# A change to a kernel

A Trainium2 kernel in raw Bass. Each change is traced through the code before it is run; then its result is given, and at the end why.

## The inputs

From the reference program:

~~~python
kernel_name = 'mk_gnn_ffn_d2_gnn_r16_4bb171'
~~~

The reference program's inputs, by name, type and shape:

~~~text
x: float32 [6250, 256]
src: int32 [100000]
dst: int32 [100000]
edge_attr_4: float32 [100000, 4]
edge_weight: float32 [100000]
L0_gnn_W1: float32 [256, 512]
L0_gnn_b1: float32 [512]
L0_gnn_W2: float32 [512, 256]
L0_gnn_b2: float32 [256]
L0_ffn_router_w: float32 [8, 256]
L0_ffn_w1: float32 [8, 256, 256]
L0_ffn_b1: float32 [8, 256]
L0_ffn_w2: float32 [8, 256, 256]
L0_ffn_b2: float32 [8, 256]
L1_gnn_mlp_w: float32 [5, 512, 256]
L1_gnn_mlp_b: float32 [5, 256]
L1_gnn_ew1: float32 [5, 1, 128]
L1_gnn_ew2: float32 [5, 3, 128]
L1_gnn_bn_g: float32 [5, 256]
L1_gnn_bn_b: float32 [5, 256]
L1_ffn_W_gat: float32 [256, 16]
L1_ffn_att_src: float32 [4, 4]
L1_ffn_att_dst: float32 [4, 4]
L1_ffn_b_gat: float32 [16]
L1_ffn_ln_gamma: float32 [16]
L1_ffn_ln_beta: float32 [16]
L1_ffn_W1: float32 [4, 256, 512]
L1_ffn_b1: float32 [4, 512]
L1_ffn_W2: float32 [4, 512, 256]
L1_ffn_b2: float32 [4, 256]
L1_ffn_edge_index: int32 [2, 65536]
~~~

## The kernel

This version passes the check below. Parts that the changes do not touch are left out, as marked.

~~~python
from contextlib import ExitStack
import concourse.bass as bass
from concourse import mybir
F32 = mybir.dt.float32
I32 = mybir.dt.int32
BF16 = mybir.dt.bfloat16
F16 = mybir.dt.float16
F32R = mybir.dt.float32r
ALU = mybir.AluOpType
ACT = mybir.ActivationFunctionType
AX = mybir.AxisListType
ds = bass.ds
P = 128
# ... lines 14 to 25 left out
NG = NT // GT
# ... lines 27 to 29 left out
S = 4
SU = S * U
AHEAD = SU - U
V = 8
LAYERS = 5
HEADS, XD = 4, 4
HX = HEADS * XD
# ... lines 37 to 40 left out
START = 1
TW = D + 4
AW = HEADS + HX
# ... lines 44 to 49 left out
NC2 = chunks_of(E2)
# ... lines 51 to 53 left out
RA, RC, RD = 3, 6, 2
HW_N, HG = 20, 2
# ... lines 56 to 59 left out
LQ = -(-(-(-(E1 - HW_N * E1 // NT) // P) + 1) // SU) * SU
# ... lines 61 to 63 left out
NQ = LQ + HQ
LP = -(-(LQ + NT - 1) // SU) * SU
# ... lines 66 to 85 left out
    def __call__(self, ins, wait=True):
# ... lines 87 to 90 left out
def hold(eng):
    eng.nop(nofuse=True)
# ... lines 93 to 108 left out
class Sort:
    def __init__(self, sp, sh, T, nchunks, key, rec, row, cw, one, cuts=(), keys=NT, win=None):
        parts, self.one, self.keys = P, one, keys
        self.sh, self.parts, self.T, self.nchunks = sh, parts, T, nchunks
# ... lines 113 to 125 left out
        self.after = sp.sb("after", [lanes, nchunks])
        self.sums = sp.ps("sums", [P, 512])
        self.earlier, self.all = self.sums[:, 0:keys], self.sums[:, apart:apart + keys]
# ... lines 129 to 133 left out
        self.link, self.summed, self.turned = sp.sem("link"), sp.sem("summed"), sp.sem("turned")
        self.after_done, self.winsum, self.rows_done = sp.sem("after_done"), sp.sem("winsum"), sp.sem("rows_done")
        self.part_done = sp.sem("part_done")
    def dve(self, nc, dve):
        sh, parts = self.sh, self.parts
# ... lines 139 to 147 left out
        before, keys = link.n, self.keys
        found = [m.bitcast(BF16)[:, 0:self.T] for m in self.mask]
        def counted(w, j):
            dve.wait_ge(self.link, START + before + w - 1)
            nc.vector.tensor_scalar(found[j], self.by16, sh.wincol[0:parts, ds(w, 1)], 0.0, ALU.is_equal, ALU.add,
                                    accum_out=self.count[:, ds(w, 1)]).then_inc(self.link, 1)
# ... lines 154 to 175 left out
    def _tables(self, nc, dve, link):
        sh = self.sh
        dve.wait_ge(self.turned, START + 1)
# ... lines 179 to 187 left out
        sh, parts, n_t, before = self.sh, self.parts, t1 - t0, link.n
# ... lines 189 to 228 left out
        sh, parts = self.sh, self.parts
# ... lines 230 to 233 left out
    def _tables_pe(self, nc, pe):
        sh = self.sh
        pe.wait_ge(self.ends_done, START + 1)
        nc.tensor.matmul(self.endps, self.ends[0:1, 1:NT + 1], sh.ones[0:1, 0:1], start=True,
                         stop=True).then_inc(self.turned, 1)
# ... lines 239 to 243 left out
class PackedSort(Sort):
# ... lines 245 to 264 left out
        self.total, self.before = sp.sb("total", [P, 1]), self.sums[:, self.spare + 8:self.spare + 9]
# ... lines 266 to 272 left out
        sh, row = self.sh, slice(PAIR_ROW, PAIR_ROW + 1)
# ... lines 274 to 310 left out
    def _tables(self, nc, dve, link):
        sh, keys, row = self.sh, self.keys, slice(PAIR_ROW, PAIR_ROW + 1)
        ends = self.ends[:, 1:keys + 1]
        last, cut, begin = (self.marks[:, n, :] for n in range(3))
# ... lines 315 to 333 left out
        dve.wait_ge(self.turned, START + 6)
# ... lines 335 to 377 left out
        nc.tensor.matmul(self.before, self.sh.below, self.total, start=True, stop=True).then_inc(self.ranked, 1)
        super().pe(nc, pe)
    def _tables_pe(self, nc, pe):
        sh = self.sh
        pe.wait_ge(self.marked, START + 1)
        for n, (k0, k1, *_) in enumerate(self.PARTS):
            for m in range(3):
                at = self.spare + n * 3 + m
                nc.tensor.matmul(self.sums[0:k1 - k0, at:at + 1], self.marks[0:1, m, k0:k1], sh.ones[0:1, 0:1],
                                 start=True, stop=True).then_inc(self.turned, 1)
        pe.wait_ge(self.after_done, START + 1)
        for step in range(2):
            if step:
                pe.wait_ge(self.rows_done, START + step)
# ... lines 392 to 448 left out
    def __init__(self, sp, sh, g, edges, cw, agg, agge=None, place=True, by=None):
        self.by = by
        self.sh, self.g, self.edges, self.cw, self.agg, self.agge = sh, g, edges, cw, agg, agge
        self.hot = [sp.sb(f"hot{s}", [P, U, P]) for s in range(S)] if place else None
        self.turns = g.turns
        self.hot_ready = sp.sem("hot_ready")
        self.bank = [sp.ps(f"bank{u}", [P, 512]) for u in range(U)]
# ... lines 456 to 515 left out
class PairAggregate(Aggregate):
# ... lines 517 to 543 left out
    def _matrices(self, nc, dve, l, i, s, edge_terms):
        dve.wait_ge(self.g.used, START + pairs_before(l) + i * SU + s * U)
        hold(dve)
        if edge_terms:
            windows = windows_of(nc, mybir.EngineType.DVE, self.cw, i * SU + s * U, U)
# ... lines 549 to 576 left out
    def act(self, nc, act, l, edge_terms, zero, before_set, after_set):
        for i in range(0, self.turns_in(l)):
            it = pairs_before(l) // SU + i
            land = numbers_of(nc, mybir.EngineType.Activation, self.land, i * S, S, NQ // U)
            for s in range(S):
# ... lines 582 to 586 left out
                for u, slot in enumerate(slots):
                    nc.scalar.copy(near[:, u, :], self.flat[:, ds(slot * TW, TW)]).then_inc(self.copied, 1)
# ... lines 589 to 596 left out
    def sp(self, nc, sp, l, edge_terms):
# ... lines 598 to 605 left out
        def give(i, s, done):
            sp.wait_ge(self.attr_made, done + START)
            hold(sp)
            sp.dma_start(self.raw[:, s * U:(s + 1) * U, :],
                         self.listed[:, ds(i * SU + s * U, U), :]).then_inc(self.raw_here[s], 16)
# ... lines 611 to 626 left out
class Blocks:
# ... lines 628 to 631 left out
        self.sh, self.table = sh, table
        self.windows, self.end = tables[:, PAIR_KEY:PAIR_KEY + HP], tables[:, PAIR_END:PAIR_END + HK]
# ... lines 634 to 639 left out
        self.bank = sp.ps("bank", [P, 2 * self.APART])
# ... lines 641 to 665 left out
    def pe(self, nc, pe):
        for n in range(0, HP, 4):
            for k, w in enumerate(numbers_of(nc, mybir.EngineType.PE, self.windows, n, 4, HK - 1)):
# ... lines 669 to 672 left out
                for b in range(0, GCODES, 512):
                    m = min(512, GCODES - b)
                    ins = nc.tensor.matmul(self.bank[:, ds((w & 1) * self.APART + b, m)], self.src_hot[j],
                                           self.cell_hot[j][:, b:b + m], start=False, stop=True,
                                           skip_group_check=True)
                ins.then_inc(self.paired, 1)
    def act(self, nc, act):
        act.wait_ge(self.zeroed, START + 1)
        act.wait_ge(self.ready, START + 1)
        for w in range(HK):
# ... lines 683 to 691 left out
            nc.scalar.copy(self.kept[w % 2], self.half(w % 2)).then_inc(self.taken, 1)
# ... lines 693 to 703 left out
class Dense:
# ... lines 705 to 707 left out
    QUARTERS, SLOTS, RING = 4, 3, 4
    PER = HW_N // QUARTERS
    LOADS = GROUPS * QUARTERS
    OWN_LAST = (NP // HW - 1) * 5 // 4
    LOAD, SPLIT, BLOCKS, FIRST, LAG = OWN_LAST + 3, OWN_LAST + 8, OWN_LAST + 14, OWN_LAST + 16, 2
    SETS = LP // U - FIRST
    CHUNKS = GROUPS * HW_N
    TABLE, SLOT, CHUNK = HW_N * 2 * D, SPAN * PER * P // 2, SPAN * P
    def __init__(self, sp, sh, rows, table, blocks, banks, at_of):
        tables = rows[PAIR_ROW:PAIR_ROW + 1, :].bitcast(I32)
        self.sh, self.table, self.blocks, self.bank = sh, table, blocks, banks
# ... lines 719 to 731 left out
        self.widened, self.spent = sp.sem("dense_widened"), sp.sem("dense_spent")
# ... lines 733 to 739 left out
    def load_table(self, nc, act, l, k0, n):
        windows = numbers_of(nc, mybir.EngineType.Activation, self.at, k0, n, NT - 1)
        for k, w in enumerate(windows):
            act.dma_start(self.halves[:, k0 + k, 1, :].bitcast(F32),
                          self.table[ds(w * P, P), 0:D]).then_inc(self.fresh_here, 16)
# ... lines 745 to 762 left out
    def widen(self, nc, act, l, i, s):
# ... lines 764 to 766 left out
        for c in self.of_set(k):
# ... lines 768 to 776 left out
            if at >= self.RING:
                act.wait_ge(self.spent, START + at - self.RING + 1)
            nc.scalar.copy(self.chunk[at % self.RING][:, 0:n * P].rearrange("p (w c) -> p w c", w=n),
                           self.slot[load % self.SLOTS][:, 0:n, m * P:(m + 1) * P]).then_inc(self.widened, 1)
    def pe(self, nc, pe, l, i, s):
# ... lines 782 to 784 left out
        for c in self.of_set(k):
# ... lines 786 to 797 left out
            ins.then_inc(self.spent, 1)
    def dve(self, nc, dve, l, i, s, settled):
# ... lines 800 to 813 left out
        for g in groups:
            n, at = self.width(g) * P, g * self.SPAN * P
            dve.wait_ge(self.spent, START + d * self.CHUNKS + (g + 1) * HW_N)
# ... lines 817 to 826 left out
class Grow:
    HB1, HB2, PRES, SLOTS1, SLOTS2, HIDS = 4, 2, 3, 3, 4, 4
    LEAD, COST1, COST2 = 64, 5.0, 1.76
    def __init__(self, sp, sh, spare, room, x0, both, x2, first, router, mixture):
        self.sh, self.tok, self.x0, self.both, self.x2 = sh, sh.agg, x0, both, x2
        self.first, self.router, self.mixture = first, router, mixture
        self.w1, self.w2 = sp.sb("w1", [P, XB, FB, self.HB2 * P]), sp.sb("w2", [P, XB * self.HB2, D])
# ... lines 834 to 866 left out
        self.xn_done, self.turned, self.kept = sp.sem("xn_done"), sp.sem("turned"), sp.sem("kept")
# ... lines 868 to 871 left out
    def sp(self, nc, sp):
        w1, b1, w2, b2 = self.first
        sp.dma_start(self.v1, w1.rearrange("(f p) h -> p f h", p=P)).then_inc(self.first_here, 16)
# ... lines 875 to 883 left out
        w1, b1, w2, b2 = self.mixture
# ... lines 885 to 887 left out
        for e in range(XB):
            sp.dma_start(self.w1[:, e], w1[e].rearrange("(f p) h -> p f h", p=P)).then_inc(self.expert_here[e], 16)
# ... lines 890 to 914 left out
    def pe(self, nc, pe):
        sh = self.sh
# ... lines 917 to 935 left out
        def turn(n):
# ... lines 937 to 942 left out
            ins.then_inc(self.turned, 1)
# ... lines 944 to 1024 left out
    def act(self, nc, act):
# ... lines 1026 to 1037 left out
        def keep(n):
            act.wait_ge(self.turned, START + n + 1)
# ... lines 1040 to 1102 left out
    def _normalise(self, nc, dve, k, x):
# ... lines 1104 to 1106 left out
        dve.wait_ge(self.turned, START + k * GT)
# ... lines 1108 to 1111 left out
    def dve(self, nc, dve):
# ... lines 1113 to 1152 left out
        for g in range(NG):
            acc, before = self.acc2[g % 3], self.acc2[(g - 1) % 3]
# ... lines 1155 to 1178 left out
class LastFfn:
# ... lines 1180 to 1183 left out
        self.acc, self.old = tiles[0:2], [tiles[2 + 2 * n:4 + 2 * n] for n in range(len(parts))]
        self.w1, self.w2 = sp.sb("w1", [P, FB, HB * P]), sp.sb("w2", [P, HB, D])
# ... lines 1186 to 1193 left out
    def sp_load(self, nc, sp):
        w1, b1, w2, b2 = self.d
        sp.dma_start(self.w1, w1.rearrange("(f p) h -> p f h", p=P)).then_inc(self.loaded, 16)
# ... lines 1197 to 1199 left out
    def sp(self, nc, sp):
        rows = self.out.shape[0] - (NG - 1) * GW
        whole, rest = rows // P, rows % P
        def load(g):
# ... lines 1204 to 1206 left out
            sp.dma_start(self.acc[j], group_rows(self.base, g)).then_inc(self.here[j], 16)
# ... lines 1208 to 1211 left out
        for g in range(NG - 1):
            sp.wait_ge(self.y_used, START + (g + 1) * GT)
            sp.dma_start(group_rows(self.out, g), self.acc[g % 2]).then_inc(self.stored[g % 2], 16)
# ... lines 1215 to 1218 left out
        sp.dma_start(self.out[at:at + whole * P, :].rearrange("(t p) d -> p t d", p=P),
                     self.acc[j][:, 0:whole, :]).then_inc(self.stored[j], 16)
        if rest:
            sp.dma_start(self.out[at + whole * P:at + rows, :],
                         self.acc[j][0:rest, whole, :]).then_inc(self.stored[j], 16)
        for k in range(2):
            sp.wait_ge(self.stored[k], (len(range(k, NG, 2)) + (1 if rest and k == j else 0)) * 16)
    def pe(self, nc, pe):
        HB = self.HB
# ... lines 1228 to 1265 left out
    def dve(self, nc, dve):
        terms = len(self.parts) + 1
        dve.wait_ge(self.loaded, 4 * 16)
        for g in range(NG):
            acc = self.acc[g % 2]
# ... lines 1271 to 1287 left out
class Norm:
    def __init__(self, sp, sh, src, normed=None, both=None, tok=None, head=None, head_out=None, add=None,
                 summed=None, depth=2):
        self.sh, self.src, self.normed, self.both, self.tok = sh, src, normed, both, tok
        self.head, self.head_out, self.add, self.summed = head, head_out, add, summed
# ... lines 1293 to 1301 left out
        self.turned, self.xn_done, self.out_done = sp.sem("turned"), sp.sem("xn_done"), sp.sem("out_done")
# ... lines 1303 to 1321 left out
    def sp(self, nc, sp):
# ... lines 1323 to 1344 left out
        def group(g, j, i, last):
            if self.depth == 2 and not last:
                load_next(g, j)
            store(g, j)
            if self.depth == 1 and not last:
                load_next(g, j)
# ... lines 1351 to 1353 left out
    PER = 3
    def dve(self, nc, dve):
        def group(g, j, i, last):
            x = self.x[j % self.depth]
            link = Chain(dve, self.link, g * self.PER)
            dve.wait_ge(self.here[j % self.depth], (i if self.depth == 2 else g) * 16 + 16)
            if self.add is not None:
                for t in range(GT):
                    dve.wait_ge(self.add_turned, START + g * GT + t + 1)
                    nc.vector.tensor_tensor(x[:, t, :], x[:, t, :], self.turn[t % 2][:, 0:D],
                                            ALU.add).then_inc(self.added[t % 2], 1)
                dve.wait_ge(self.added[0], START + (g + 1) * 4)
                dve.wait_ge(self.added[1], START + (g + 1) * 3)
            for t in range(GT):
                ins = nc.vector.bn_stats(self.stats[:, t, :], x[:, t, :])
            link(ins)
            hold(dve)
            for t in range(GT):
                ins = nc.vector.bn_aggr(self.mv[:, t, :], self.stats[:, t, :])
            link(ins)
            nc.vector.tensor_scalar(self.rstd, self.mv[:, :, 1], LN_EPS, None, ALU.add).then_inc(self.var_done, 1)
            dve.wait_ge(self.root_done, START + g + 1)
            link(nc.vector.reciprocal(self.rstd, self.rstd))
            if self.normed is not None or self.both is not None:
                dve.wait_ge(self.stored, START + g * (16 * self.stores))
            if self.tok is not None:
                dve.wait_ge(self.turned, START + g * GT)
            for t in range(GT):
                ins = nc.vector.tensor_scalar(self.xn[:, t, :], x[:, t, :], self.mv[:, t, 0:1],
                                              self.rstd[:, t:t + 1], ALU.subtract, ALU.mult)
                ins.then_inc(self.xn_done, 1)
            dve.wait_ge(self.xn_done, START + (g + 1) * GT)
            if self.both is not None:
                nc.vector.tensor_tensor(self.sum, x, self.xn, ALU.add).then_inc(self.out_done, 1)
            else:
                nc.vector.sem_inc(self.out_done, 1)
            if self.head is not None:
                dve.wait_ge(self.head_done, START + (g + 1) * GT)
                nc.vector.tensor_copy(self.head_out[:, ds(g * GT, GT), :],
                                      self.prod[:, 0:GT * 64].rearrange("p (t m) -> p t m", t=GT)[:, :, 0:self.M]
                                      ).then_inc(self.head_used, 1)
        self.groups(dve, group)
    def pe(self, nc, pe):
        if self.add is None and self.tok is None:
            return
        for g in range(0, NG):
# ... lines 1400 to 1416 left out
            for t in range(GT):
# ... lines 1418 to 1423 left out
                ins.then_inc(self.turned, 1)
# ... lines 1425 to 1428 left out
    def act(self, nc, act):
        for g in range(0, NG):
# ... lines 1431 to 1438 left out
            for t in range(GT if self.tok is not None else 0):
                j = t % 2
                act.wait_ge(self.turned, START + g * GT + t + 1)
                if self.head is not None:
                    act.wait_ge(self.head_done, START + g * GT)
                    nc.scalar.copy(self.slot[:, t, :], self.turn[2 + j][:, 0:D]).then_inc(self.slotted, 1)
                nc.scalar.copy(self.tok[:, :, ds((g * GT + t) * P, P)],
                               self.turn[2 + j][:, 0:D].rearrange("p (f n) -> p f n", f=FB)).then_inc(self.copied[j], 1)
class Degree:
    COLS = 16
    STEPS = -(-E1T // COLS)
    def __init__(self, sp, sh, win, rec, out):
        self.sh, self.win, self.rec, self.place, self.out = sh, win, rec, rec[:, :, 1], out
# ... lines 1452 to 1456 left out
        bank = sp.ps("bank", [P, 512])
# ... lines 1458 to 1461 left out
        self.dinv_done, self.turned = sp.sem("dinv_done"), sp.sem("turned")
# ... lines 1463 to 1465 left out
    def dve_end(self, nc, dve):
        sh = self.sh
        dve.wait_ge(self.counted, START + self.STEPS)
# ... lines 1469 to 1476 left out
        dve.wait_ge(self.turned, START + 1)
# ... lines 1478 to 1485 left out
    def pe_end(self, nc, pe):
        pe.wait_ge(self.dinv_done, START + 1)
        nc.tensor.transpose(self.col, self.dinv, self.sh.ident[0:NT, 0:NT]).then_inc(self.turned, 1)
# ... lines 1489 to 1536 left out
class Layers:
# ... lines 1538 to 1543 left out
        self.sh, self.scat, self.given, self.table = sh, scat, given, table
# ... lines 1545 to 1553 left out
        self.a.hot = [hots[:, s * U * P:(s + 1) * U * P].rearrange("p (u n) -> p u n", u=U) for s in range(S)]
# ... lines 1555 to 1596 left out
        sh = self.sh
# ... lines 1598 to 1655 left out
    def pe(self, nc, pe):
        sh = self.sh
# ... lines 1658 to 1676 left out
        def own(l, m):
            pe.wait_ge(self.own_added, START + self.own_base(l) + m)
            hold(pe)
            for o in range(FB):
                for kk in range(FB):
                    ins = nc.tensor.matmul(self.own[:, o, 0:HW], self.w[:, kk, o * P:(o + 1) * P],
                                           sh.h[:, kk, ds(m * HW, HW)], start=(kk == 0),
                                           stop=(l == 0 and kk == FB - 1))
                if l:
                    ins = nc.tensor.matmul(self.own[:, o, 0:HW], self.ewm[:, o * P:(o + 1) * P],
                                           self.agge[:, ds(m * HW, HW)], start=False, stop=True)
# ... lines 1688 to 1697 left out
        for l in range(LAYERS):
# ... lines 1699 to 1701 left out
            for i in range(self.a.turns_in(l)):
                for s in range(S):
                    self.a.pe_set(nc, pe, l, i, s, l == 0)
                    m = self.own_at(l, i, s)
                    if m is not None:
# ... lines 1707 to 1717 left out
    def dve(self, nc, dve):
        sh = self.sh
# ... lines 1720 to 1742 left out
        def add_own(at, m):
            dve.wait_ge(self.own_done, START + at + m + 1)
            hold(dve)
            here = sh.agg[:, :, ds(m * HW, HW)]
# ... lines 1747 to 1754 left out
        def after_set(l, i, s):
# ... lines 1756 to 1758 left out
            if m is not None:
# ... lines 1760 to 1805 left out
class Shares:
    def __init__(self, sp, v, E, all_first, share, tiles=None):
        self.v, self.E, self.all_first, self.share = v, E, all_first, share
        if tiles is None:
            tiles = [sp.sb(n, [P, NT, E]) for n in ("rank", "cmp", "ex")] + [sp.sb(n, [P, NT]) for n in ("most", "total")]
        self.rank, self.cmp, self.ex, self.most, self.total = tiles
        self.low_done, self.ex_done = sp.sem("gate_low"), sp.sem("gate_ex")
    def dve(self, nc, dve, link):
# ... lines 1814 to 1817 left out
        dve.wait_ge(self.ex_done, START + 1)
# ... lines 1819 to 1828 left out
    def act(self, nc, act):
        act.wait_ge(self.low_done, START + 1)
        nc.scalar.activation(self.ex, self.ex, ACT.Exp).then_inc(self.ex_done, 1)
class Tail:
    EARLY, ALL = 2, 3
    HB = 4
    SETS = NC2 // U
    PER = SETS // NG
# ... lines 1837 to 1852 stand in the diff
        self.keep = room[:, self.HB * GW:(self.HB + FB) * GW].rearrange("p (t d) -> p t d", t=GT)
        self.rows = [sp.sb(f"rows{s}", [P, U, GAW]) for s in range(S)]
        self.att = sp.sb("att", [P, 5, HX])
        self.row = sp.sb("row", [P, NT, GAW])
        self.prod = sp.sb("prod", [P, NT, HX])
        self.node = sp.sb("node", [P, NT, 2 * HEADS])
        self.top, self.low = sp.sb("top", [P, NT, HEADS]), sp.sb("low", [P, NT, HEADS])
        self.sums = sp.sb("sums", [P, NT, AW])
        self.cold = [sp.sb(f"cold{j}", [P, U, P], BF16) for j in range(2)]
        self.off = sp.sb("off", [P, HEADS, P], BF16)
        self.R = U * TRI
        self.spreads = [sp.sb(f"spreads{j}", [self.R, HEADS, P], BF16) for j in range(2)]
# ... lines 1865 to 1872 stand in the diff
        early = room[0:3, self.HB * GW:(self.HB + FB) * GW]
        self.b2q = early.bitcast(BF16)[:, 0:self.ALL * 3 * D].rearrange("p (e q d) -> p e q d", e=self.ALL, q=3)
        self.b2r = flat[0:3, NC2 * AW:NC2 * AW + self.ALL * D].rearrange("p (e d) -> p e d", e=self.ALL)
        self.b2s = sp.sb("b2s", [3, self.ALL, D], BF16)
        self.red = [sp.sb(f"red{h}", [P, U, HEADS]) for h in range(2)]
        self.target = sp.sb("target", [P, V, 2 * HEADS])
        self.z, self.z2 = sp.sb("z", [P, V, HEADS]), sp.sb("z2", [P, V, HEADS])
        self.pay, self.pay_rest = [sp.sb(f"pay{h}", [P, V, AW]) for h in range(2)], sp.sb("pay_rest", [P, V, AW])
        self.pay3 = [sp.sb(f"pay3_{h}", [P, 3, V, AW], BF16) for h in range(2)]
        self.node3 = sp.sb("node3", [P, NT, 3, 2 * HEADS], BF16)
        self.acc = sp.ps("acc", [P, 1024])
        self.bank = [sp.ps("bank", [P, 512]), self.acc[:, 0:512]]
# ... lines 1885 to 1888 left out
        self.pt, self.pn = self.tr.bitcast(BF16), halves(self.bank[0])
        self.whole = self.acc[:, self.FROM:self.FROM + NT * AW].rearrange("p (t c) -> p t c", c=AW)
        self.loaded, self.stored = sp.sem("loaded", dma=True), sp.sem("stored", dma=True)
        self.here = [sp.sem(f"here{s}", pool_dma=True) for s in range(S)]
        names = ("link", "rows_ready", "kept", "cold_ready", "maxed", "hot2", "turn_done", "turn_kept",
                 "nodes_done", "z_done", "ex_done", "split", "pay_done", "paid", "cleared")
        (self.link, self.rows_ready, self.kept, self.cold_ready, self.maxed, self.hot2, self.turn_done,
         self.turn_kept, self.nodes_done, self.z_done, self.ex_done, self.split, self.pay_done, self.paid,
# ... lines 1897 to 1906 left out
    def pieces(self, j):
        total = self.EARLY * self.UNIT
        return [divmod(n, self.UNIT) for n in range(j * total // self.PER, (j + 1) * total // self.PER)]
    def unit(self, g, e):
        return g * self.EARLY + e if e < self.EARLY else NG * self.EARLY + g
    def sp(self, nc, sp):
# ... lines 1913 to 1917 left out
        for g in range(0, NG):
            for e in range(self.EARLY):
# ... lines 1920 to 1922 left out
        for g in range(0, NG):
            sp.wait_ge(self.y_kept, START + (self.unit(g, self.EARLY) + 1) * GT)
            hold(sp)
            sp.dma_start(group_rows(self.ys[self.EARLY], g), self.keep).then_inc(self.y_stored, 16)
        sp.wait_ge(self.y_stored, START + NG * self.ALL * 16)
    def pool(self, nc, pool):
        nc.gpsimd.memset(self.sel_f, 1.0).then_inc(self.consts, 1)
        nc.gpsimd.iota(self.of_head_i, [[-1, HEADS]], base=0, channel_multiplier=1).then_inc(self.made, 1)
# ... lines 1931 to 1938 left out
        nodes = lambda c: self.edges.bitcast(I32)[:, c, 0:1]
        for i in range(0, self.SETS // S):
# ... lines 1941 to 1950 left out
    def landed(self, eng, g, j):
        eng.wait_ge(self.here[j % S], (g * (self.PER // S) + j // S + 1) * (16 * U))
    def act(self, nc, act):
        sh = self.sh
        def arrived(g, j):
            k = g * self.PER + j
            act.wait_ge(self.tr_done, START + k + 1)
            act.wait_ge(self.spread, START + (k - 1) * U if not isinstance(k, int) or k else START)
# ... lines 1959 to 1962 left out
        def lift(g, j):
            k, s = g * self.PER + j, j % S
            self.landed(act, g, j)
            hold(act)
            nc.scalar.copy(self.thirds[j % 2], self.rows[s][:, :, AW:GAW].bitcast(BF16)).then_inc(self.lifted, 1)
            nc.scalar.copy(self.all[:, ds(k * U, U), :], self.rows[s][:, :, 0:AW]).then_inc(self.kept, 1)
        def experts(g, pieces):
            for e, n in pieces:
                at = self.unit(g, e)
                if n < self.UP:
                    b, m = divmod(n, 2)
                    if n == 0:
                        act.wait_ge(self.y_done, START + at * GT)
                    act.wait_ge(self.pre_done, START + at * self.UP + n + 1)
                    nc.scalar.activation(self.hid[:, b, m * HW:(m + 1) * HW], self.pre[n % 2][:, 0:HW], ACT.Gelu,
                                         bias=self.b1[:, e * self.HB + b:e * self.HB + b + 1]).then_inc(self.gelu_done, 1)
                else:
                    t = n - self.UP
                    if t == 0:
                        act.wait_ge(self.y_stored, START + at * 16)
                    act.wait_ge(self.y_done, START + at * GT + t + 1)
                    nc.scalar.copy(self.keep[:, t, :], self.y[t % 2][:, 0:D]).then_inc(self.y_kept, 1)
# ... lines 1985 to 1988 left out
        def turn(g, last):
            for j in range(self.PER):
                if not (last and j + 1 == self.PER):
                    arrived(g, j + 1)
                experts(g, self.pieces(j))
                if not last or j + 2 < self.PER:
                    lift(g, j + 2)
        for g in range(0, NG - 1):
            turn(g, False)
# ... lines 1998 to 2019 stand in the diff
    def pe(self, nc, pe):
        sh = self.sh
        def turn_rows(g, j):
            k = g * self.PER + j
            pe.wait_ge(self.lifted, START + k + 1)
            if not isinstance(k, int) or k:
                pe.wait_ge(self.spread_ready, START + k)
            nc.tensor.matmul(self.tr[0:self.R, 0:P], self.thirds[j % 2].rearrange("p u w -> p (u w)"), self.ident,
                             start=True, stop=True).then_inc(self.tr_done, 1)
        def chunk(g, j, u):
            k = g * self.PER + j
# ... lines 2031 to 2039 left out
        def up(g, e, n):
# ... lines 2041 to 2045 left out
            for f in range(FB):
                ins = nc.tensor.matmul(self.pre[n % 2][:, 0:HW], self.w1[e][:, f, b * P:(b + 1) * P],
                                       sh.h[:, f, ds(g * GW + m * HW, HW)], start=(f == 0), stop=(f == FB - 1))
# ... lines 2049 to 2065 left out
        def turn(g, last):
            for j in range(self.PER):
# ... lines 2068 to 2072 left out
                if not (last and j + 1 == self.PER):
                    turn_rows(g, j + 1)
                chunk(g, j, 2)
                chunk(g, j, 3)
                for e, n in some[1:]:
                    piece(g, e, n)
        pe.wait_ge(self.consts, START + 3)
        turn_rows(0, 0)
# ... lines 2081 to 2093 stand in the diff
            for u, w in enumerate(windows):
                ins = nc.tensor.matmul(self.pn[h][:, u * 6 * HEADS:(u + 1) * 6 * HEADS], self.turned[h][:, u, :],
                                       self.node3[:, ds(w, 1), :, :].rearrange("p o q c -> p (o q c)"),
# ... lines 2097 to 2131 stand in the diff
        to = self.top[:, ds(w, 1), :]
        nc.vector.tensor_tensor(to, to, red, ALU.max).then_inc(self.maxed, 1)
    def dve(self, nc, dve):
        sh = self.sh
        link = Chain(dve, self.link)
        dve.wait_ge(self.loaded, 5 * 16)
        across = lambda n: self.att[:, n:n + 1, :].to_broadcast([P, NT, HX])
# ... lines 2139 to 2146 left out
        link(nc.vector.tensor_copy(self.row[:, :, HEADS:AW], self.h16))
        source, rest = self.row[:, :, 0:HEADS], self.low
        thirds = self.row[:, :, AW:GAW].bitcast(BF16)
# ... lines 2150 to 2154 left out
        link(nc.vector.tensor_copy(self.ident, sh.ident))
        link(nc.vector.tensor_copy(self.ones3, sh.ones[0:3, :]))
        for a in range(HEADS):
            link(nc.vector.tensor_scalar(self.off[:, a, :], sh.ident, -BIG, None, ALU.mult))
# ... lines 2159 to 2162 left out
        link(nc.vector.tensor_scalar(self.b2s, self.b2q[:, :, 0, :], sh.ident[0:3, 0:1], None, ALU.mult))
        for q in range(1, 3):
            link(nc.vector.scalar_tensor_tensor(self.b2s, self.b2q[:, :, q, :], sh.ident[0:3, q:q + 1], self.b2s,
# ... lines 2166 to 2169 left out
        def matrices(g, j):
            k = g * self.PER + j
            if not isinstance(k, int) or k > 1:
                dve.wait_ge(self.spread, START + (k - 1) * U)
                hold(dve)
            for u in range(U):
                ins = nc.vector.tensor_scalar(self.cold[j % 2][:, u, :], sh.iota, self.edges[:, ds(k * U + u, 1), 1],
                                              None, ALU.not_equal)
            ins.then_inc(self.cold_ready, 1)
        def largest(g, j, last):
            k = g * self.PER + j
            if not last:
                matrices(g, j + 1)
            red = self.red[j % 2]
            windows = windows_of(nc, mybir.EngineType.DVE, self.cw, k * U, U)
            for u, w in enumerate(windows):
# ... lines 2186 to 2188 left out
                if u:
                    self._max(nc, dve, k * U + u - 1, windows[u - 1], red[:, u - 1:u, :])
            self._max(nc, dve, k * U + U - 1, windows[U - 1], red[:, U - 1:U, :])
        matrices(0, 0)
        for g in range(0, NG - 1):
            for j in range(self.PER):
                largest(g, j, False)
        for j in range(self.PER):
            largest(NG - 1, j, j + 1 == self.PER)
        dve.wait_ge(self.maxed, START + NC2)
        nc.vector.memset(self.acc, 0.0).then_inc(self.cleared, 1)
# ... lines 2200 to 2208 left out
        link(nc.vector.scalar_tensor_tensor(self.low, self.top, 0.2, self.top, ALU.mult, ALU.max))
        nc.vector.tensor_tensor(self.low, self.low, self.node[:, :, HEADS:2 * HEADS],
                                ALU.subtract).then_inc(self.self_low, 1)
        dve.wait_ge(self.self_ex, START + 1)
        nc.vector.tensor_copy(self.sums[:, :, 0:HEADS], self.low)
        wide = self.low.rearrange("p t (a o) -> p t a o", o=1).to_broadcast([P, NT, HEADS, XD])
        link(nc.vector.tensor_tensor(by_head(self.sums[:, :, HEADS:AW]), by_head(self.h16), wide, ALU.mult))
# ... lines 2216 to 2227 stand in the diff
            pay, rest, pay3 = self.pay[h], self.pay_rest, self.pay3[h]
            dve.wait_ge(self.split, START + k * 4 + (part + 1))
            if part == 0:
                nc.vector.tensor_copy(pay3[:, 0], pay).then_inc(self.split, 1)
            elif part == 1:
                nc.vector.tensor_tensor(rest, pay, pay3[:, 0], ALU.subtract).then_inc(self.split, 1)
            elif part == 2:
# ... lines 2235 to 2241 stand in the diff
            dve.wait_ge(self.ex_done, START + k)
            hold(dve)
            nc.vector.tensor_reduce(self.target, parts, AX.X, ALU.add).then_inc(self.z_done, 1)
            dve.wait_ge(self.z_done, START + k * 4 + 1)
            nc.vector.tensor_tensor(self.z, rows[:, :, 0:HEADS], self.target[:, :, 0:HEADS],
                                    ALU.add).then_inc(self.z_done, 1)
            dve.wait_ge(self.z_done, START + k * 4 + 2)
            nc.vector.scalar_tensor_tensor(self.z2, self.z, 0.2, self.z, ALU.mult, ALU.max).then_inc(self.z_done, 1)
# ... lines 2250 to 2273 stand in the diff
        link(nc.vector.reciprocal(self.low, den))
        wide = self.low.rearrange("p t (a o) -> p t a o", o=1).to_broadcast([P, NT, HEADS, XD])
        link(nc.vector.tensor_tensor(by_head(self.prod), by_head(out), wide, ALU.mult))
        link(nc.vector.tensor_tensor(self.prod, self.prod, across(2), ALU.add))
        mean = self.top[:, :, 0]
        over = self.top[:, :, 0:1].to_broadcast([P, NT, HX])
# ... lines 2280 to 2293 left out
class AddTurned:
    def __init__(self, sp, sh, table):
        self.sh, self.table = sh, table
# ... lines 2297 to 2299 left out
        self.turned, self.added = sp.sem("turned"), sp.sem("added")
    def sp(self, nc, sp):
        def load(t, j, n):
            sp.wait_ge(self.turned, START + t - 1) if n is None else sp.wait_ge(self.turned, START)
            hold(sp)
            sp.dma_start(self.x[j], self.table[ds(t * P, P), :]).then_inc(self.here[j], 16)
# ... lines 2306 to 2311 left out
    def pe(self, nc, pe, i, j):
# ... lines 2313 to 2316 left out
        for f in range(FB):
            ins = nc.tensor.transpose(self.turn[:, f * P:(f + 1) * P], self.x[j][:, f * P:(f + 1) * P],
                                      self.sh.ident)
        ins.then_inc(self.turned, 1)
    def dve(self, nc, dve, t):
        dve.wait_ge(self.turned, START + t + 1)
        hold(dve)
        to = self.sh.agg[:, :, ds(t * P, P)]
        nc.vector.tensor_tensor(to, to, self.turn.rearrange("p (f n) -> p f n", f=FB), ALU.add).then_inc(self.added, 1)
class Spread:
    FROM = LQ // P
    def __init__(self, sp, sh, take, numbers, srcs, pair_q, pair_w, place, source, cell):
        self.sh, self.numbers, self.pair_q, self.pair_w, self.place = sh, numbers, pair_q, pair_w, place
        self.srcs, self.blocks = srcs[:, self.FROM * P:NQ], (source, cell)
        n = NQ - self.FROM * P
        self.lane = take(P, 1)
        self.turned = [take(P, P) for j in range(2)]
# ... lines 2334 to 2337 left out
        self.got, self.fits, self.group = take(P, HP), take(P, HP), take(P, HP)
# ... lines 2339 to 2345 left out
        for n in range(len(self.parts)):
            self.made_by.append(self.made_by[-1] + (3 if n >= self.FROM else 2))
    def pe(self, nc, pe):
        def flip(n):
            k, m = self.parts[n]
            ins = nc.tensor.transpose(self.turn[0:m, n % 2, :], self.numbers[:, k:k + m], self.sh.ident)
            if n >= self.FROM:
                k = k - self.FROM * P
                ins = nc.tensor.transpose(self.turn[0:m, 2 + n % 2, :], self.code[:, k:k + m], self.sh.ident)
            ins.then_inc(self.flipped, 1)
        flip(0)
        for n, (k, m) in enumerate(self.parts):
            pe.wait_ge(self.made, START + self.made_by[n + 1])
            if n + 1 < len(self.parts):
                if n + 1 == self.FROM:
                    pe.wait_ge(self.coded, START + 1)
                flip(n + 1)
            last = n == len(self.parts) - 1
            for b in range(0, NPR, 512):
                c = min(512, NPR - b)
                ins = nc.tensor.matmul(self.sums[:, b:b + c], self.turned[n % 2][0:m, :],
                                       self.picks[n % 2][0:m, b:b + c], start=(n == 0), stop=last)
            if n >= self.FROM:
                ins = nc.tensor.matmul(self.code_sums[:, 0:HP], self.code_turned[n % 2][0:m, :],
                                       self.picks[n % 2][0:m, LP:NPR], start=(n == self.FROM), stop=last)
            ins.then_inc(self.taken, 1)
    def _codes(self, nc, link):
        sh, code, i, j = self.sh, self.code, self.code_i, self.code_j
# ... lines 2374 to 2383 left out
    def dve(self, nc, dve):
# ... lines 2385 to 2387 left out
        for n, (k, m) in enumerate(self.parts):
# ... lines 2389 to 2393 left out
            nc.vector.tensor_copy(self.turned[n % 2][0:m, :], self.turn[0:m, n % 2, :]).then_inc(self.made, 1)
            if n >= self.FROM:
# ... lines 2396 to 2400 left out
        group = self.group
        link(nc.vector.tensor_scalar(group, place, -GROUP_FAR / 2, None, ALU.is_lt))
        link(nc.vector.scalar_tensor_tensor(place, group, GROUP_FAR, place, ALU.mult, ALU.add))
# ... lines 2404 to 2409 left out
        link(nc.vector.scalar_tensor_tensor(cell, group, -float(GCODES), cell, ALU.mult, ALU.add))
# ... lines 2411 to 2414 left out
def program(nc, x, src, dst, edge_attr_4, edge_weight, L0_gnn_W1, L0_gnn_b1, L0_gnn_W2, L0_gnn_b2, L0_ffn_router_w,
# ... lines 2416 to 2420 left out
    listA, listC, listD = (table(n, [P * c, r]) for n, c, r in
                           (("listA", NC1, RA), ("listC", NQ, RC), ("listD", NC2, RD)))
# ... lines 2423 to 2427 left out
    with ExitStack() as whole:
        sb = lambda name, shape, dt=F32: whole.enter_context(nc.sbuf_tensor(name, shape, dt))[:]
        sh = Shared()
        rows = sb("rows", [P, NP])
        cwD = rows[64:65, 0:NC2].bitcast(I32)
        sh.agge = rows[0:4, :]
        sh.h = sb("h", [P, FB, NP])
        agg_at = nc.sbuf_base
        sh.agg = sb("agg", [P, FB, NP])
        sh.inside_h = lambda name, word, words: nc.alloc_sbuf_tensor_at(name, [P, words], F32R,
                                                                        offset=agg_at + 4 * word)[:]
        sh.ident, sh.iota, sh.ones = (sb(n, [P, P]) for n in ("ident", "iota", "ones"))
        sh.wincol = sb("wincol", [P, KEYS])
        sh.src_count, sh.first = rows[:, NP - NT:NP], sb("first", [P, 1])
        sh.scale, sh.shift, sh.dinv_col = sb("scale", [P, FB]), sb("shift", [P, FB]), sb("dinv_col", [P, NT])
# ... lines 2443 to 2463 left out
        sh.chunkrow, sh.below = take(P, max(NC1, NPR)), take(P, P)
# ... lines 2465 to 2478 left out
        def setup(space):
# ... lines 2480 to 2483 left out
            pads = [sp_.sb(f"pad{n}", [P, c, r]) for n, c, r in ((0, NC1, RA), (1, NQ, RC), (2, NC2, RD))]
# ... lines 2485 to 2497 left out
            with nc.Block() as block:
# ... lines 2499 to 2521 left out
                def _(pool):
# ... lines 2523 to 2534 left out
                    nc.gpsimd.memset(sh.ident, 0.0).then_inc(const, 1)
# ... lines 2536 to 2559 left out
                def _(act):
# ... lines 2561 to 2563 left out
                    nc.scalar.copy(recA[:, :, 2], wt_sb).then_inc(recs, 1)
                    nc.scalar.copy(recC.bitcast(I32)[:, :, 0], src_sb)
                    nc.scalar.copy(recC[:, :, 2:6], attr_sb)
                    nc.scalar.copy(recD.bitcast(I32)[:, :, 0], from_sb).then_inc(recs, 1)
# ... lines 2568 to 2582 left out
                bank, numbers_made = numbers.ps("bank", [P, 512]), numbers.sem("made")
# ... lines 2584 to 2608 left out
        def first_sums(space):
            sp_ = space("sums")
            edges = sp_.sb("edges", [P, NC1, RA])
# ... lines 2612 to 2616 left out
            with nc.Block() as block:
                @block.sync
                def _(sp):
                    sp.dma_start(edges.rearrange("p c w -> p (c w)"), lanes(listA)).then_inc(here, 16)
# ... lines 2621 to 2713 left out
        def messages(space):
            sp_ = space("msg")
            edges = sp_.sb("edges", [P, NQ], I32)
# ... lines 2717 to 2790 left out
        def last_mixture(space):
            sp_ = space("gat")
            share = sp_.sb("share", [P, NT, XD])
            with ExitStack() as part:
                space2 = lambda n: Space(nc, part, sp_.sems, "gat_" + n)
                q = space2("in")
                h16, edges = q.sb("h16", [P, NT, HX]), q.sb("edges", [P, NC2, RD])
                w1 = [q.sb(f"w1_{e}", [P, FB, Tail.HB * P]) for e in range(Tail.ALL)]
# ... lines 2799 to 2801 left out
                with ExitStack() as part1:
# ... lines 2803 to 2805 left out
                    with nc.Block() as block:
                        @block.sync
                        def _(sp):
# ... lines 2809 to 2812 left out
                            for e in range(Tail.ALL):
                                sp.dma_start(w1[e], L1_ffn_W1[e].rearrange("(f p) h -> p f h", p=P)).then_inc(here, 16)
# ... lines 2815 to 2884 left out
~~~

## The check

Each version is built for the chip and then run in the instruction-level simulator with its race detector on. The run must end, and the outputs must be finite and agree with the reference within bounds. A version can fail by a data race, a semaphore race, a deadlock, NaN or inf, wrong values, a read of memory that it has not written, or a refusal by the build. The simulator fills memory that was never written with NaN and refuses most reads of bytes that still belong to an earlier tile.

## Change 1, to the kernel above

~~~diff
--- before.py
+++ after.py
@@ -1837,16 +1837,17 @@
     UP, DOWN = 2 * HB, GT
     UNIT = UP + DOWN
     STEPS = NC2 // (V * NG)
+    ALL_STEPS = NC2 // V
+    HOTS = 4
     FROM = 512 % AW
     NEAR = [0, 2, 4, 6, None, 9, 10, 12, 13, 14]
     FAR = [1, 3, 5, 7, 8, None, 11, None, None, None]
     assert STEPS * V * NG == NC2 and STEPS == len(NEAR) == len(FAR)
-    assert PER * NG == SETS and PER % S == 0
+    assert PER * NG == SETS and PER % S == 0 and HOTS == 2 * EARLY
     def __init__(self, sp, sh, h16, table, edges, cw, share, d, weights, ys, room):
         self.sh, self.h16, self.table, self.edges, self.cw, self.d = sh, h16, table, edges, cw, d
         self.share, self.ys = share, ys
         self.w1, self.w2, self.b1, self.b2 = weights
-        self.pairs = NC2 // (2 * V)
         flat = sh.agg.rearrange("p f n -> p (f n)")
         self.all = flat[:, 0:NC2 * AW].rearrange("p (c w) -> p c w", w=AW)
         self.hid = room[:, 0:self.HB * GW].rearrange("p (b n) -> p b n", b=self.HB)
@@ -1865,8 +1866,9 @@
         self.sel = sp.sb("sel", [self.R, U, P], BF16)
         self.sel_f = self.prod.rearrange("p t h -> p (t h)")[0:self.R, 0:U * P].rearrange("p (u n) -> p u n", u=U)
         self.of_head, self.of_head_i = sp.sb("of_head", [self.R, HEADS]), sp.sb("of_head_i", [self.R, HEADS], I32)
-        spent = self.w1[self.EARLY - 1].rearrange("p f h -> p (f h)").bitcast(BF16)
-        self.hot = [spent[:, h * V * P:(h + 1) * V * P].rearrange("p (u n) -> p u n", u=V) for h in range(2)]
+        spent = [self.w1[e].rearrange("p f h -> p (f h)").bitcast(BF16) for e in range(self.HOTS // 2)]
+        self.hot = [spent[h // 2][:, h % 2 * V * P:(h % 2 + 1) * V * P].rearrange("p (u n) -> p u n", u=V)
+                    for h in range(self.HOTS)]
         self.turned = [sp.sb(f"turned{h}", [P, V, P], BF16) for h in range(2)]
         self.ident = sp.sb("ident", [P, P], BF16)
         self.ones3 = sp.sb("ones3", [3, P], BF16)
@@ -1998,22 +2000,24 @@
         turn(NG - 1, True)
         act.wait_ge(self.self_low, START + 1)
         nc.scalar.activation(self.low, self.low, ACT.Exp).then_inc(self.self_ex, 1)
-        def keep_turned(k, h):
+        def keep_turned(k):
             act.wait_ge(self.turn_done, START + k + 1)
-            nc.scalar.copy(self.turned[h].rearrange("p u n -> p (u n)"), self.pt).then_inc(self.turn_kept, 1)
-        def group(g, last):
+            nc.scalar.copy(self.turned[k % 2].rearrange("p u n -> p (u n)"), self.pt).then_inc(self.turn_kept, 1)
+        def group(g):
             for j in range(self.STEPS):
-                k, h = g * self.STEPS + j, j % 2
+                k = g * self.STEPS + j
                 act.wait_ge(self.z_done, START + k * 4 + 4)
-                nc.scalar.activation(self.pay[h][:, :, 0:HEADS], self.z, ACT.Exp).then_inc(self.ex_done, 1)
-                if not (last and j + 1 == self.STEPS):
-                    keep_turned(k + 1, 1 - h)
-                came = ([self.FAR[j - 1]] if j else []) + [self.NEAR[j]]
-                experts(g, [(self.EARLY, n) for n in came if n is not None])
-        keep_turned(0, 0)
-        for g in range(0, NG - 1):
-            group(g, False)
-        group(NG - 1, True)
+                nc.scalar.activation(self.pay[k % 2][:, :, 0:HEADS], self.z, ACT.Exp).then_inc(self.ex_done, 1)
+                if j and self.FAR[j - 1] is not None:
+                    experts(g, [(self.EARLY, self.FAR[j - 1])])
+                if k + 2 < self.ALL_STEPS:
+                    keep_turned(k + 2)
+                if self.NEAR[j] is not None:
+                    experts(g, [(self.EARLY, self.NEAR[j])])
+        for k in range(2):
+            keep_turned(k)
+        for g in range(0, NG):
+            group(g)
         act.wait_ge(self.var_done, START + 1)
         nc.scalar.activation(self.top[:, :, 0], self.top[:, :, 0], ACT.Sqrt).then_inc(self.root_done, 1)
         self.gate.act(nc, act)
@@ -2081,13 +2085,14 @@
         for g in range(0, NG - 1):
             turn(g, False)
         turn(NG - 1, True)
-        def turn_hots(k, h):
+        def turn_hots(k):
             pe.wait_ge(self.hot2, START + k + 1)
             pe.wait_ge(self.turn_kept, START + k)
             for u in range(V):
-                ins = nc.tensor.transpose(self.pt[:, u * P:(u + 1) * P], self.hot[h][:, u, :], self.ident)
+                ins = nc.tensor.transpose(self.pt[:, u * P:(u + 1) * P], self.hot[k % self.HOTS][:, u, :], self.ident)
             ins.then_inc(self.turn_done, 1)
-        def look_up(k, h):
+        def look_up(k):
+            h = k % 2
             windows = windows_of(nc, mybir.EngineType.PE, self.cw, k * V, V)
             pe.wait_ge(self.turn_kept, START + k + 1)
             hold(pe)
@@ -2097,35 +2102,34 @@
                                        start=True, stop=True)
             ins.then_inc(self.nodes_done, 1)
             return windows
-        def pay(k, h, windows):
+        def pay(k, windows):
             pe.wait_ge(self.pay_done, START + k + 1)
             for u, w in enumerate(windows):
                 for q in range(3):
-                    ins = nc.tensor.matmul(self.acc[:, ds(w * AW + self.FROM, AW)], self.hot[h][:, u, :],
-                                           self.pay3[h][:, q, u, :], start=False, stop=True, skip_group_check=True)
+                    ins = nc.tensor.matmul(self.acc[:, ds(w * AW + self.FROM, AW)], self.hot[k % self.HOTS][:, u, :],
+                                           self.pay3[k % 2][:, q, u, :], start=False, stop=True, skip_group_check=True)
             ins.then_inc(self.paid, 1)
-        def group(g, last, windows):
+        def group(g, windows):
             for j in range(self.STEPS):
-                k, h = g * self.STEPS + j, j % 2
-                more = not (last and j + 1 == self.STEPS)
-                if more:
-                    turn_hots(k + 1, 1 - h)
+                k = g * self.STEPS + j
+                after = look_up(k + 1) if k + 1 < self.ALL_STEPS else None
+                if k + 2 < self.ALL_STEPS:
+                    turn_hots(k + 2)
                 if self.NEAR[j] is not None:
                     piece(g, self.EARLY, self.NEAR[j])
-                after = look_up(k + 1, 1 - h) if more else None
-                pay(k, h, windows)
+                pay(k, windows)
                 windows = after
                 if self.FAR[j] is not None:
                     piece(g, self.EARLY, self.FAR[j])
             return windows
         pe.wait_ge(self.reduced, START + NC2 + 1)
         pe.wait_ge(self.gelu_done, START + NG * self.EARLY * self.UP)
-        turn_hots(0, 0)
-        windows = look_up(0, 0)
+        turn_hots(0)
+        turn_hots(1)
+        windows = look_up(0)
         pe.wait_ge(self.cleared, START + 1)
-        for g in range(0, NG - 1):
-            windows = group(g, False, windows)
-        group(NG - 1, True, windows)
+        for g in range(0, NG):
+            windows = group(g, windows)
     def _max(self, nc, dve, c, w, red):
         dve.wait_ge(self.reduced, START + c + 2)
         dve.wait_ge(self.maxed, START + c)
@@ -2216,12 +2220,12 @@
         dve.wait_ge(self.kept, START + self.SETS)
         dve.wait_ge(self.gelu_done, START + NG * self.EARLY * self.UP)
         hold(dve)
-        def edge_matrices(k, h):
-            if not isinstance(k, int) or k:
-                dve.wait_ge(self.paid, START + k - 1)
+        def edge_matrices(k):
+            if k >= self.HOTS:
+                dve.wait_ge(self.paid, START + k - self.HOTS + 1)
                 hold(dve)
             for u in range(V):
-                ins = nc.vector.tensor_scalar(self.hot[h][:, u, :], sh.iota, self.edges[:, ds(k * V + u, 1), 1], None,
+                ins = nc.vector.tensor_scalar(self.hot[k % self.HOTS][:, u, :], sh.iota, self.edges[:, ds(k * V + u, 1), 1], None,
                                               ALU.is_equal)
             ins.then_inc(self.hot2, 1)
         def cut(k, h, part):
@@ -2235,7 +2239,8 @@
                 nc.vector.tensor_copy(pay3[:, 1], rest).then_inc(self.split, 1)
             else:
                 nc.vector.tensor_tensor(pay3[:, 2], rest, pay3[:, 1], ALU.subtract).then_inc(self.pay_done, 1)
-        def step(k, h, last):
+        def step(k):
+            h = k % 2
             rows = self.all[:, ds(k * V, V), :]
             parts = self.pn[h][:, 0:V * 6 * HEADS].rearrange("p (u q c) -> p u c q", u=V, q=3)
             dve.wait_ge(self.nodes_done, START + k + 1)
@@ -2250,24 +2255,23 @@
             dve.wait_ge(self.z_done, START + k * 4 + 3)
             nc.vector.tensor_tensor(self.z, self.z2, self.target[:, :, HEADS:2 * HEADS],
                                     ALU.subtract).then_inc(self.z_done, 1)
-            if not last:
-                edge_matrices(k + 1, 1 - h)
+            if k + 2 < self.ALL_STEPS:
+                edge_matrices(k + 2)
             dve.wait_ge(self.ex_done, START + k + 1)
+            if k >= 2:
+                dve.wait_ge(self.paid, START + k - 1)
+            hold(dve)
             pay = self.pay[h][:, :, HEADS:AW].rearrange("p u (a x) -> p u a x", a=HEADS)
             ex = self.pay[h][:, :, 0:HEADS].rearrange("p u (a o) -> p u a o", o=1).to_broadcast([P, V, HEADS, XD])
             nc.vector.tensor_tensor(pay, rows[:, :, HEADS:AW].rearrange("p u (a x) -> p u a x", a=HEADS), ex,
                                     ALU.mult).then_inc(self.split, 1)
             for part in range(4):
                 cut(k, h, part)
-        edge_matrices(0, 0)
-        for h in range(2):
-            step(h, h, False)
-        for i in range(1, self.pairs - 1):
-            for h in range(2):
-                step(i * 2 + h, h, False)
-        for h in range(2):
-            step(self.pairs * 2 - 2 + h, h, h == 1)
-        dve.wait_ge(self.paid, START + NC2 // V)
+        for k in range(2):
+            edge_matrices(k)
+        for k in range(self.ALL_STEPS):
+            step(k)
+        dve.wait_ge(self.paid, START + self.ALL_STEPS)
         link(nc.vector.tensor_tensor(self.sums, self.sums, self.whole, ALU.add))
         den, out = self.sums[:, :, 0:HEADS], self.sums[:, :, HEADS:AW]
         link(nc.vector.tensor_scalar(den, den, 1e-16, None, ALU.add))
~~~

### Trace

1. The diff, hunk by hunk.
- Constants: `ALL_STEPS = NC2 // V`, `HOTS = 4`, an assert; `self.pairs` goes.
- `self.hot` grows from two bf16 tiles in `w1[1]` to four, in `w1[0]` and `w1[1]`.
- ACT: `keep_turned` runs two steps ahead, with the FAR expert piece before it and the NEAR piece after it. Touches `turned`, `pt`, `turn_kept`.
- PE: `turn_hots` is two ahead and `look_up` one ahead, at the head of each step. Touches `pt`, `pn`, `hot`, `pay3`, `acc`, `nodes_done`, `turn_done`.
- DVE `edge_matrices`: the `paid` wait becomes `START + k - self.HOTS + 1`.
- DVE `step`: `edge_matrices(k + 2)`, a new `paid` wait at `START + k - 1`, a new `hold`, and flat loops.

2. Sizes of `hot`. One `w1[e]` is `[P, FB, 4 * P]` fp32, so 512*FB words or 1024*FB bf16 values. One hot tile is V*P = 1024 values. The old code sliced 2048 values from `w1[1]`, and each of the two buffers now gives the same slices: `h % 2` is 0 or 1 and `h // 2` is 0 or 1. The assert holds as 4 == 2*2. No allocation grows.

3. Is `w1[0]` still read by the early experts when hot is written? DVE waits `self.gelu_done, START + NG * self.EARLY * self.UP` before the first matrices. That counts all gelus for e = 0 and e = 1, and each follows the matmuls reading `w1[e]`. Later pieces use e = 2, so `w1[2]`. Closed by that wait.

4. Reuse of hot. `edge_matrices(4)`, issued in step 2, waits paid >= START+1, so `pay(0)` has finished with slot 0. At step k the call for k+2 waits START+k-1, the completion of `pay(k - 2)`, and (k+2)%4 equals (k-2)%4. The transpose that read the slot precedes that pay on PE. Closed. Numbers 0 to 3 use four fresh slots.

5. `pay3[h]`: step k overwrites what `pay(k - 2)` read. Before the cuts comes `dve.wait_ge(self.paid, START + k - 1)`, and pay(k-2) gives exactly the (k-1)th increment. Step 2 waits START+1; the last step waits START+ALL_STEPS-2. Closed. ACT's exp into `pay[k % 2]` is after `z_done` START+4k+4; the cuts reading step k-2's `pay` were waited through `split` in that step. `pay_rest` is rewritten in step k after the part-3 read of step k-1, with many later DVE instructions between on the same FIFO queue, among them z operations whose `z_done` increments were waited; the write follows the read there.

6. `self.z`: does DVE overwrite it while ACT reads? Step k waits `ex_done` START+k+1 before it ends, so step k+1 starts afterwards. Closed.

7. `pt` and `turned`. `turn_hots(k + 2)` waits `turn_kept` START+k+2, so copy k+1 has left `pt`. `keep_turned(k + 2)` rewrites `turned[k % 2]` after `turn_done` START+k+3; that transpose set follows `look_up(k)` and `look_up(k + 1)` on PE, and the skill's TensorE page states that matmuls complete in program order. Closed.

8. Does the order deadlock? Start: DVE makes matrices 0 and 1; PE transposes 0; ACT keeps 0; PE transposes 1; ACT keeps 1; `look_up(0)` runs. At k=0 PE runs `look_up(1)` and waits at `turn_hots(2)` for matrices 2, which DVE makes in step 0 before needing ex 0. ACT gives ex 0 after z 0. `pay(0)` follows. At k, `look_up(k + 1)` needs copy k+1, made by ACT in iteration k-1. That iteration first does FAR[j-2], which PE issued in step k-2. NEAR[6]=10 needs y bank 0 from n=8, FAR[4], copied in ACT iteration 5. NEAR[9]=14 needs 12, copied in iteration 7. ACT and PE both take pieces in the order 0..14, and FAR[9] is None, so no piece is lost at a group edge. At the end the k+2 guards match on all three engines. The exact waits inside `piece` are left out; the printed lines show no cycle.

9. Semaphore counts: above START, `hot2`, `turn_done`, `turn_kept`, `nodes_done` and `paid` each have one incrementing engine and rise by one per k. The final wait, START+ALL_STEPS, equals the old START+NC2//V. Closed.

10. `pn`. `self.pn = halves(self.bank[0])`, and `bank[0]` is `sp.ps("bank", [P, 512])`: 512 fp32, 2 KiB, one PSUM bank. Each `pn[h]` uses V*6*HEADS = 192 columns, and both come from this one bank. Same half first: `look_up(k + 2)` waits for copy k+2, which follows exp k, which waited for z of step k, after the `tensor_reduce` of `pn[k % 2]`. So no bytes are overwritten early.

11. Is `look_up(k + 1)` ordered against the DVE reduce of step k, which reads the other half of the same bank? Before the change, `look_up(k+1)` waited `turn_kept` START+k+2, and ACT gave copy k+1 only after `act.wait_ge(self.z_done, START + k * 4 + 4)`, so after the reduce of step k. After the change, copy k+1 comes in iteration k-1, after z of step k-1 only. For k=0, copies 0 and 1 are made before the ACT loop, with no `z_done` wait of the loop ahead of them.

12. By hand, k=0: `look_up(0)` raises `nodes_done` to START+1. DVE waits for that and `ex_done` START+0, then issues `tensor_reduce(self.target, parts, ...)` reading `pn[0]`. PE needs only `cleared` START+1 and `turn_kept` START+2 for `look_up(1)`, which writes `pn[1]`. `cleared` comes from a memset issued before the steps. Neither wait depends on the reduce. For k=5: PE passes `pay(4)` on `pay_done` START+5, the end of DVE step 4; copy 6 was given by ACT iteration 4. `look_up(6)` writes `pn[0]` just as DVE starts the reduce of `pn[1]`; only FAR[4] may separate them, and it is no ordering.

13. Does anything else order the pair? `hold` is a nop on one engine. `nodes_done` goes from PE to DVE for k, not back. `pay(k)` on PE comes after `look_up(k + 1)`. `turn_hots(k + 2)` depends on DVE step k but also follows `look_up(k + 1)`. So the pair is unordered at every k up to ALL_STEPS-2. The Trainium skill's PSUM page states that a TensorE write and a VectorE read of one bank and quadrant at once is a collision even at disjoint columns, and that ordering must be by bank. Both span all 128 partitions.

14. Ranking. Slots, counts and byte-level hazards in steps 2 to 9 close. The removed dependence of the lookup on the previous reduce leaves PE writing `bank[0]` while DVE may read it, first at k=0 and again each step. Disjoint columns mean values would otherwise be right, so the fault would be met as a PSUM bank conflict; the remaining doubt is whether the two accesses are caught as overlapping. The forecast is a data race.

Verdict before the run: it fails with a data race (chance of passing: 37 in 100).

### Result

The version failed with a data race.

~~~text
PsumBankConflict: PSUM bank conflict (core 0): PE WRITE(gat_att_bank) and the earlier DVE READ(gat_att_bank) both use PSUM bank 2, partitions 0-31, and nothing orders them: the earlier instruction is DVE instruction #15142 and engine PE is only synchronized with DVE instructions through #15141.
Prior Instruction I-229507 : DVE TensorReduce out=[dt.float32@gat_att_target_set:[[64, 128], [1, 64]]] in=[dt.float32@gat_att_bank_set:[[512, 128], [24, 8], [1, 8], [8, 3]]] op=AluOpType.add axis=AxisListType.X  update:S[gat_att_z_done]++1
Current Instruction I-208550 :  PE Matmult out=[dt.float32@gat_att_bank_set+256:[[512, 128], [1, 24]]] in=[dt.bfloat16@gat_att_node3_set:R[PE_tmp_208548][[1176, 128], [1, 24]], dt.bfloat16@gat_att_turned1_set:[[1024, 128], [1, 128]]] start_tensor_calc=True stop_tensor_calc=True tile_size=(128, 128) tile_position=(0, 0) 
~~~

## Trying a fix

Steps 11 to 13 found it: DVE TensorReduce #15142, updating `gat_att_z_done`, reads `gat_att_bank`; the PE Matmult from `gat_att_turned1` writes it at +256, synchronized only through #15141. `look_up(k)` needs the first `z_done` count of step k-1, lost by moving `keep_turned` ahead.

~~~diff
--- before.py
+++ after.py
@@ -2096,4 +2096,6 @@
             windows = windows_of(nc, mybir.EngineType.PE, self.cw, k * V, V)
             pe.wait_ge(self.turn_kept, START + k + 1)
+            if k:
+                pe.wait_ge(self.z_done, START + k * 4 - 3)
             hold(pe)
             for u, w in enumerate(windows):
~~~

For k = 1 the wait is START+1, the reduce of step 0; each later one names the reduce of step k-1. Later `z_done` increments wait for that count. The reduce needs `look_up(k - 1)` and exp k-2, both independent of the waiting lookup, so no cycle appears. Four hot tiles and early transposes stay. The remaining risk is a hidden fault in the left-out lines of `piece` or in `paid`, whose later increments now rest on PE order. Chance of passing: 87 in 100.

The patched version passed the check.

The run confirms that the named pair no longer conflicts and that no further fault shows in the simulator; the patched version was not run on a chip. The patch cures the fault: `look_up(k)` now waits for the preceding step's reduce, the order that the shared bank requires. It gives up overlap of those two. The four hot tiles and the early transposes stay. The left-out lines of `piece`, which the forecast doubted, caused no failure.

## Why change 1 failed

The deciding rule is that two engines must be ordered by PSUM bank and quadrant, even for disjoint columns; it comes from the message and the skill's PSUM page. Before the change the lookup was protected indirectly: ACT's copy waited for the last `z_done` count of the preceding step, and so for its reduce. A chip could meet the fault too: the page reports PSUM_COLLISION and wrong read data when a TensorE write and a VectorE read of one bank and quadrant overlap in time. No chip run is shown.

The trace in hindsight. The forecast was right. Step 11 decided it by comparing the old and new `turn_kept` chains; step 10 supplied the shared bank and step 12 the first pair, which the offsets in the message fit. The result settles step 14's doubt whether disjoint columns count as a conflict. The patched version supports the closures of steps 2 to 9 in the simulator. Step 8's absence of a cycle rested partly on the left-out waits of `piece`; the patched version ran to its end.

To carry over. When a change moves one engine's access to a PSUM bank ahead of another engine's access to the same bank and 32-partition quadrant, even in other columns, check that something still orders the two, and look for an order that used to come indirectly, as here through a third engine's copy.
